# A change to a kernel

A Trainium2 kernel in raw Bass. Each change is traced through the code before it is run; then its result is given, and at the end why.

## The inputs

From the reference program:

~~~python
kernel_name = 'mk_xattn_seq_d1_seqx_r8_172d52'
_drawn_inputs = setup_inputs
def setup_inputs(seed: int=0):
    np.random.seed(seed)
    _w = jnp.asarray
    def _rec_inputs():
        import jax
        import jax.numpy as jnp
        _rk = jax.random.key(seed)
        x = 7.22e-05 + 1 * jax.random.normal(jax.random.fold_in(_rk, 1), (8, 100, 128), jnp.float32)
        _lenS = 100 - jax.random.randint(jax.random.fold_in(_rk, 7), (8,), 0, max(1, 100 // 4) + 1, jnp.int32)
        _lenS2 = 1444 - jax.random.randint(jax.random.fold_in(_rk, 8), (8,), 0, max(1, 1444 // 4) + 1, jnp.int32)
        _ctx_1024P = jax.random.normal(jax.random.fold_in(_rk, 11), (8, 16, 128), jnp.float32)
        _ctx_1024c = jax.random.dirichlet(jax.random.fold_in(_rk, 511), 0.3 * jnp.ones((16,), jnp.float32), (8, 1444))
        _ctx_1024t = jnp.einsum('bsk,bkd->bsd', _ctx_1024c, _ctx_1024P)
        _ctx_1024t = _ctx_1024t * jax.lax.rsqrt(jnp.mean(jnp.square(_ctx_1024t)) + 1e-12) * 0.953939
        ctx_1024 = 4.13588e-05 + 0.999923 * (_ctx_1024t + 0.3 * jax.random.normal(jax.random.fold_in(_rk, 611), (8, 1444, 128), jnp.float32))
        return (x, ctx_1024)
    x, ctx_1024 = _rec_inputs()
    def _L0_xattn_setup():
        import jax, jax.numpy as jnp
        import numpy as np
        N_HEAD, M_DIM, K_DIM, V_DIM = (16, 128, 64, 64)
        LN_EPS = 1e-05
        key = jax.random.key(seed)
        ks = jax.random.split(key, 10)
        B, L = (4, 256)
        q = jax.random.normal(ks[0], (B, L, M_DIM), dtype=jnp.float32)
        k = jax.random.normal(ks[1], (B, L, M_DIM), dtype=jnp.float32)
        v = jax.random.normal(ks[2], (B, L, M_DIM), dtype=jnp.float32)
        s = 1.0 / np.sqrt(M_DIM)
        W_qs = jax.random.normal(ks[3], (M_DIM, N_HEAD * K_DIM), dtype=jnp.float32) * s
        W_ks = jax.random.normal(ks[4], (M_DIM, N_HEAD * K_DIM), dtype=jnp.float32) * s
        W_vs = jax.random.normal(ks[5], (M_DIM, N_HEAD * V_DIM), dtype=jnp.float32) * s
        fc_w = jax.random.normal(ks[6], (N_HEAD * V_DIM, M_DIM), dtype=jnp.float32) * (1.0 / np.sqrt(N_HEAD * V_DIM))
        fc_b = jnp.zeros((M_DIM,), dtype=jnp.float32)
        ln_g = jnp.ones((M_DIM,), dtype=jnp.float32)
        ln_b = jnp.zeros((M_DIM,), dtype=jnp.float32)
        return {'q': q, 'k': k, 'v': v, 'W_qs': W_qs, 'W_ks': W_ks, 'W_vs': W_vs, 'fc_w': fc_w, 'fc_b': fc_b, 'ln_g': ln_g, 'ln_b': ln_b}
    _L0_xattn_all = _L0_xattn_setup()
    _L0_xattn_in = {k: v for k, v in _L0_xattn_all.items() if k in ('W_qs', 'W_ks', 'W_vs', 'fc_w', 'fc_b', 'ln_g', 'ln_b')}
    del _L0_xattn_all
    return {'x': x, 'ctx_1024': ctx_1024, 'L0_xattn_W_qs': _L0_xattn_in['W_qs'], 'L0_xattn_W_ks': _L0_xattn_in['W_ks'], 'L0_xattn_W_vs': _L0_xattn_in['W_vs'], 'L0_xattn_fc_w': _L0_xattn_in['fc_w'], 'L0_xattn_fc_b': _L0_xattn_in['fc_b'], 'L0_xattn_ln_g': _L0_xattn_in['ln_g'], 'L0_xattn_ln_b': _L0_xattn_in['ln_b']}
def setup_inputs(seed=0):
    import zlib
    import numpy as np
    out = dict(_drawn_inputs(seed))
    spreads = {'L0_xattn_fc_b': (0.0, 0.1), 'L0_xattn_ln_g': (1.0, 0.2), 'L0_xattn_ln_b': (0.0, 0.1)}
    factors = {}
    for name, (base, spread) in spreads.items():
        noise = np.random.default_rng([zlib.crc32(name.encode()), seed]).standard_normal(out[name].shape)
        drawn = base * np.exp(spread * noise) if base else spread * noise
        out[name] = jnp.asarray(drawn.astype(out[name].dtype))
    for name, factor in factors.items():
        out[name] = (out[name] * factor).astype(out[name].dtype)
    return out
~~~

## The kernel

This version passes the check below.

~~~python
from contextlib import ExitStack
import concourse.bass as bass
from concourse import mybir
F32 = mybir.dt.float32
F32R = mybir.dt.float32r
ALU = mybir.AluOpType
ACT = mybir.ActivationFunctionType
AX = mybir.AxisListType
P = 128
HEADS = 16
WARM_UP = 8
KD = 64
TEMPERATURE = float(KD) ** 0.5
LN_EPS = 1e-5
SLOTS = 12
CHUNKS = 3
CS = SLOTS // CHUNKS
QG = 4
RING = 5
TBANKS = 2
GROUPS = [range(0, 3), range(3, 6), range(6, 9), range(9, 13)]
NG = len(GROUPS)
SIDE = {3: [("q", 0)], 4: [("proj", 0)], 5: [("ctxT", 0)], 6: [("q", 1)], 8: [("ctxT", 1)], 9: [("q", 2)],
        11: [("ctxT", 2)], 12: [("q", 3)]}
NEXT = ("q", "ctxT")
PREV = ("proj",)
def cross_attention(nc, x, ctx, w_q, w_k, w_v, fc_w, fc_b, ln_g, ln_b, out):
    B, Q, D = x.shape
    K = ctx.shape[1]
    V = fc_w.shape[1]
    ROWS = HEADS * Q
    TILES = -(-ROWS // P)
    PAIRS = HEADS * KD // P
    FULL, REST = divmod(K, SLOTS)
    assert D == P and V == P and Q <= P and REST == CS and TILES == GROUPS[-1].stop
    def keys_on(c):
        return FULL + 1 if c == 0 else FULL
    WIDTH = [CS * keys_on(c) for c in range(CHUNKS)]
    START = [sum(WIDTH[:c]) for c in range(CHUNKS)]
    assert sum(WIDTH) == K and max(WIDTH) <= 512
    def rows(t):
        return min(P, ROWS - P * t)
    def group_of(t):
        return next(g for g in range(NG) if t in GROUPS[g])
    def group_rows(g):
        return sum(rows(t) for t in GROUPS[g])
    NC = CHUNKS * TILES
    QBLOCKS = HEADS // QG
    QB = QG * Q
    def q_block_of(t):
        return (P * t + rows(t) - 1) // QB
    def step_entries(t):
        scores = [("s", t + 1, c) for c in range(CHUNKS)]
        side = [(kind, t, n) for kind, n in SIDE.get(t, [])]
        return side + scores if t == TILES - 1 else scores + side
    order = [e for t in range(TILES) for e in step_entries(t)]
    short = -len(order) % RING
    rounds = [RING] * ((len(order) - short * (RING - 1)) // RING) + [RING - 1] * short
    bank_of = dict(zip(order, [bank for r in rounds for bank in range(r)], strict=True))
    early = ([("xT", 0), ("wqT", 0), ("wkT", 0), ("A", 0), ("A", 1)] + [("ctxT", c) for c in range(CHUNKS)]
             + [("q", 0)] + [("s", 0, c) for c in range(CHUNKS)]
             + [("q", 1), ("wqT", 1), ("wkT", 1), ("A", 2), ("A", 3), ("q", 2), ("q", 3), ("xT", 1)])
    LATE = {0: [("wvT", 0), ("wvT", 1)], 1: [("M", 0), ("M", 1)], 2: [("M", 2), ("M", 3)]}
    late = [e for t in LATE for e in LATE[t]]
    PRODUCT = {}
    for g in range(NG):
        each = SLOTS // len(GROUPS[g])
        for i, t in enumerate(GROUPS[g]):
            PRODUCT[t] = range(each * i, each * i + each)
    early_bank = {e: n % RING for n, e in enumerate(early)}
    def copied(e):
        return sum(f[0] not in ("s", "q", "ctxT") for f in early[:early.index(e) + 1])
    with ExitStack() as stack:
        def sb(name, shape, dt=F32):
            return stack.enter_context(nc.sbuf_tensor(name, shape, dt))
        def sem(name):
            return stack.enter_context(nc.semaphore(name))
        ident = sb("ident", [P, P])
        recip_line = nc.dram_tensor("recip_line", [NG, 512], F32, kind="Internal").ap()
        zeros = sb("zeros", [P, P])
        one = sb("one", [P, 1, 1])
        ctx_in = sb("ctx_in", [P, SLOTS, P])
        ctx_hi = sb("ctx_hi", [P, SLOTS, P], F32R)
        ctx_lo = sb("ctx_lo", [P, SLOTS, P], F32R)
        ctxT_hi = sb("ctxT_hi", [P, 2, K], F32R)
        ctxT_lo = sb("ctxT_lo", [P, 2, K], F32R)
        q_hi = sb("q_hi", [P, TILES * P], F32R)
        q_lo = sb("q_lo", [P, TILES * P], F32R)
        weights = sb("weights", [P, 2, K])
        wt_hi = [sb(f"wt_hi{i}", [P, SLOTS, group_rows(2 + i)], F32R) for i in range(2)]
        wt_lo = [sb(f"wt_lo{i}", [P, SLOTS, group_rows(2 + i)], F32R) for i in range(2)]
        mx = sb("mx", [P, TILES, CHUNKS])
        neg_max = sb("neg_max", [P, TILES])
        row_sum = sb("row_sum", [P, TILES, CHUNKS])
        total = sb("total", [P, TILES])
        recip = sb("recip", [P, TILES])
        recip_rows = sb("recip_rows", [P, P * len(GROUPS[-1])])
        attended = sb("attended", [P, ROWS])
        A = sb("A", [P, HEADS, P])
        M = sb("M", [P, HEADS, P])
        xT = sb("xT", [P, B * Q])
        x_in = sb("x_in", [Q, B, P])
        x_res = sb("x_res", [Q, B, P])
        w_in = sb("w_in", [P, HEADS * KD])
        wk_in = sb("wk_in", [P, HEADS * KD])
        wT = sb("wT", [P, PAIRS, P])
        wkT = sb("wkT", [P, PAIRS, P])
        fc_in = sb("fc_in", [P, PAIRS, P])
        rows_in = sb("rows_in", [Q, 3, P])
        y = sb("y", [Q, P])
        y_sum, y_mean, squares = sb("y_sum", [Q, 1]), sb("y_mean", [Q, 1]), sb("squares", [Q, 1])
        centred = sb("centred", [Q, P])
        z = sb("z", [Q, B, P])
        var = sb("var", [Q, B])
        std = sb("std", [Q, B])
        unused = sb("unused", [Q, 1])
        rstd = sb("rstd", [Q, B])
        ring = [stack.enter_context(nc.psum_tensor(f"ring{i}", [P, 512], F32)) for i in range(RING)]
        tbank = [stack.enter_context(nc.psum_tensor(f"tbank{i}", [P, CS, P], F32)) for i in range(TBANKS)]
        pv = stack.enter_context(nc.psum_tensor("pv", [P, 512], F32))
        ident_zeroed, ident_ready = sem("ident_zeroed"), sem("ident_ready")
        filler_set = sem("filler_set")
        x_loaded, wq_loaded, wk_loaded, wv_loaded = sem("x_loaded"), sem("wq_loaded"), sem("wk_loaded"), sem("wv_loaded")
        fc_loaded, rows_loaded, ctx_loaded = sem("fc_loaded"), sem("rows_loaded"), sem("ctx_loaded")
        zeros_set = sem("zeros_set")
        early_filled, early_copied = sem("early_filled"), sem("early_copied")
        late_filled, late_copied = sem("late_filled"), sem("late_copied")
        x_res_ready = sem("x_res_ready")
        scores_ready = sem("scores_ready")
        chunk_max = sem("chunk_max")
        max_ready = sem("max_ready")
        exp_done = sem("exp_done")
        wt_ready = sem("wt_ready")
        wt_hi_done = sem("wt_hi_done")
        wt_lo_done = sem("wt_lo_done")
        pv_done = sem("pv_done")
        total_ready = sem("total_ready")
        recip_ready = sem("recip_ready")
        recip_stored = sem("recip_stored")
        rows_spread = sem("rows_spread")
        attended_done = sem("attended_done")
        q_ready, q_hi_done, q_lo_done = sem("q_ready"), sem("q_hi_done"), sem("q_lo_done")
        ctxT_ready, ctxT_hi_done, ctxT_lo_done = sem("ctxT_ready"), sem("ctxT_hi_done"), sem("ctxT_lo_done")
        ctx_hi_done, ctx_lo_done = sem("ctx_hi_done"), sem("ctx_lo_done")
        proj_ready = sem("proj_ready")
        y_ready, mean_ready, centred_ready = sem("y_ready"), sem("mean_ready"), sem("centred_ready")
        squares_ready, z_ready = sem("squares_ready"), sem("z_ready")
        var_ready, std_ready, rstd_ready, result_ready, stored = sem("var_ready"), sem("std_ready"), sem("rstd_ready"), sem("result_ready"), sem("stored")
        def batches(eng, body):
            body(0, True, False)
            with eng.Fori(1, B - 1) as b:
                body(b, False, False)
            body(B - 1, False, True)
        def in_batch(kind, first, last):
            return not (first and kind in PREV) and not (last and kind in NEXT)
        def side_work(t, first, last):
            return [(kind, n) for kind, n in SIDE.get(t, []) if in_batch(kind, first, last)]
        def there(e, first, last):
            if e[0] == "s":
                return not (last and e[1] == TILES)
            return in_batch(e[0], first, last)
        def read_out(e, b):
            kind, t, n = e
            if kind == "s":
                return exp_done, b * NC + (CHUNKS * t + n + 1)
            if kind == "q":
                return q_lo_done, b * QBLOCKS + (QBLOCKS + n + 1)
            if kind == "ctxT":
                return ctxT_lo_done, b * CHUNKS + (CHUNKS + n + 1)
            return y_ready, b
        def early_read_out(e):
            if e[0] in ("s", "q", "ctxT"):
                n = e[2] if e[0] == "s" else e[1]
                return {"s": exp_done, "q": q_lo_done, "ctxT": ctxT_lo_done}[e[0]], n + 1
            return early_copied, copied(e)
        def bank_free(e, b, first, last):
            bank = bank_of[e]
            before = [f for f in order[:order.index(e)] if bank_of[f] == bank and there(f, first, last)]
            if before:
                return read_out(before[-1], b)
            if first:
                return early_read_out([f for f in early if early_bank[f] == bank][-1])
            return read_out([f for f in order if bank_of[f] == bank][-1], b - 1)
        block = stack.enter_context(nc.Block())
        def load_ctx(sp, b):
            sp.dma_start(ctx_in[0:FULL, :, :],
                         ctx[b, 0:SLOTS * FULL, :].rearrange("(p s) d -> p s d", s=SLOTS)).then_inc(ctx_loaded, 16)
            sp.dma_start(ctx_in[FULL:FULL + 1, 0:CS, :],
                         ctx[b, SLOTS * FULL:K, :].rearrange("(p s) d -> p s d", s=CS)).then_inc(ctx_loaded, 16)
        @block.sync
        def _(sp):
            sp.dma_start(x_in[:, :, :], x.rearrange("b q d -> q b d")).then_inc(x_loaded, 16)
            sp.dma_start(w_in[:, :], w_q).then_inc(wq_loaded, 16)
            sp.dma_start(fc_in[:, :, :], fc_w.rearrange("(n p) d -> p n d", p=P)).then_inc(fc_loaded, 16)
            sp.wait_ge(early_filled, copied(("wqT", 1)))
            sp.dma_start(w_in[:, :], w_v).then_inc(wv_loaded, 16)
            def spread_reciprocals(b, g, first):
                n = len(GROUPS[g])
                sp.wait_ge(recip_ready, b * NG + g + 1)
                sp.dma_start(recip_line[g, 0:P * n].rearrange("(p t) -> p t", t=n),
                             recip[:, GROUPS[g].start:GROUPS[g].stop]).then_inc(recip_stored, 16)
                sp.wait_ge(recip_stored, b * 16 * NG + 16 * (g + 1))
                if not (first and g == 0):
                    sp.wait_ge(attended_done, b * NG + g)
                sp.dma_start(recip_rows[:, 0:P * n], recip_line[g:g + 1, 0:P * n].broadcast_to([P, P * n]))\
                  .then_inc(rows_spread, 16)
            def body(b, first, last):
                if not last:
                    sp.wait_ge(ctx_lo_done, b * CHUNKS + CHUNKS)
                    sp.wait_ge(ctxT_ready, b * CHUNKS + CHUNKS)
                    load_ctx(sp, b + 1)
                for g in range(NG):
                    spread_reciprocals(b, g, first)
            batches(sp, body)
            sp.wait_ge(result_ready, B // 2)
            sp.dma_start(out[0:B // 2].rearrange("b q d -> q b d"), z[:, 0:B // 2, :]).then_inc(stored, 16)
            sp.wait_ge(result_ready, B)
            sp.dma_start(out[B // 2:B].rearrange("b q d -> q b d"), z[:, B // 2:B, :]).then_inc(stored, 16)
            sp.wait_ge(stored, 32)
        @block.gpsimd
        def _(pool):
            pool.memset(ident[:, :], 0.0).then_inc(ident_zeroed, 1)
            pool.wait_ge(ident_zeroed, 1)
            pool.affine_select(out=ident[:, :], in_=ident[:, :], compare_op=ALU.not_equal, fill=1.0, base=0,
                               pattern=[[-1, P]], channel_multiplier=1).then_inc(ident_ready, 1)
            pool.memset(one[:, :, :], 1.0).then_inc(filler_set, 1)
            for part in (q_hi, q_lo):
                pool.memset(part[:, ROWS:TILES * P].bitcast(F32), 0.0).then_inc(filler_set, 1)
            def body(b, first, last):
                if first:
                    pool.wait_ge(filler_set, 1)
                pool.wait_ge(ctx_loaded, b * 32 + 32)
                for c in range(CHUNKS):
                    part = (slice(0, keys_on(c)), slice(CS * c, CS * c + CS))
                    if not first:
                        pool.wait_ge(pv_done, b * NG * CHUNKS + (c + 1 - CHUNKS))
                    pool.tensor_tensor(ctx_hi[part], ctx_in[part],
                                       one[0:keys_on(c), :, :].broadcast_to([keys_on(c), CS, P]), ALU.mult).then_inc(ctx_hi_done, 1)
                    pool.wait_ge(ctx_hi_done, b * CHUNKS + c + 1)
                    pool.tensor_tensor(ctx_lo[part], ctx_in[part], ctx_hi[part].bitcast(F32), ALU.subtract)\
                        .then_inc(ctx_lo_done, 1)
                if first:
                    pool.wait_ge(x_loaded, 16)
                    pool.wait_ge(rows_loaded, 48)
                    pool.tensor_tensor(x_res[:, :, :], x_in[:, :, :],
                                       rows_in[:, 0:1, :].broadcast_to([Q, B, P]), ALU.add).then_inc(x_res_ready, 1)
            batches(pool, body)
        @block.tensor
        def _(pe):
            def scores(dst, parity, t, c):
                lhs = slice(P * t, P * t + P)
                keys = slice(START[c], START[c] + WIDTH[c])
                o = dst[:, 0:WIDTH[c]]
                pe.matmul(o, q_hi[:, lhs], ctxT_hi[:, parity, keys], start=True, stop=False)
                pe.matmul(o, q_hi[:, lhs], ctxT_lo[:, parity, keys], start=False, stop=False)
                pe.matmul(o, q_lo[:, lhs], ctxT_hi[:, parity, keys], start=False, stop=True).then_inc(scores_ready, 1)
            def transpose_ctx(dst, c):
                n = keys_on(c)
                for i in range(CS):
                    last = pe.transpose(dst[:, n * i:n * i + n], ctx_in[0:n, CS * c + i, :], ident[0:n, 0:n])
                last.then_inc(ctxT_ready, 1)
            def project_queries(dst, b, n):
                for i in range(QG):
                    last = pe.matmul(dst[:, Q * i:Q * i + Q], A[:, QG * n + i, :], xT[:, bass.ds(b * Q, Q)],
                                     start=True, stop=True)
                last.then_inc(q_ready, 1)
            def transpose_w(dst, source, n):
                for i in range(4):
                    pair = 4 * n + i
                    last = pe.transpose(dst[:, P * i:P * i + P], source[:, P * pair:P * pair + P], ident[:, :])
                return last
            def merge(dst, right, n):
                for i in range(4):
                    h = 8 * (n // 2) + 2 * i + n % 2
                    half = slice(KD * (h % 2), KD * (h % 2) + KD)
                    last = pe.matmul(dst[:, P * i:P * i + P], wT[half, h // 2, :], right[half, h // 2, :],
                                     start=True, stop=True)
                return last
            pe.wait_ge(zeros_set, 1)
            for _ in range(WARM_UP):
                pe.matmul(pv[:, 0:P], zeros[:, :], zeros[:, :], start=True, stop=True)
            pe.wait_ge(ident_ready, 1)
            for n, e in enumerate(early):
                dst = ring[early_bank[e]]
                if n >= RING:
                    pe.wait_ge(*early_read_out(early[n - RING]))
                kind = e[0]
                if kind == "xT":
                    pe.wait_ge(x_loaded, 16)
                    for i in range(B // 2):
                        last = pe.transpose(dst[:, Q * i:Q * i + Q], x_in[:, B // 2 * e[1] + i, :], ident[0:Q, 0:Q])
                    last.then_inc(early_filled, 1)
                elif kind in ("wqT", "wkT"):
                    pe.wait_ge(wq_loaded if kind == "wqT" else wk_loaded, 16)
                    transpose_w(dst, w_in if kind == "wqT" else wk_in, e[1]).then_inc(early_filled, 1)
                elif kind == "A":
                    pe.wait_ge(early_copied, copied(("wkT", e[1] // 2)))
                    merge(dst, wkT, e[1]).then_inc(early_filled, 1)
                elif kind == "ctxT":
                    pe.wait_ge(ctx_loaded, 32)
                    transpose_ctx(dst, e[1])
                elif kind == "q":
                    pe.wait_ge(early_copied, copied(("A", 2 * (e[1] // 2) + 1)))
                    project_queries(dst, 0, e[1])
                else:
                    pe.wait_ge(ctxT_lo_done, e[2] + 1)
                    pe.wait_ge(q_lo_done, 1)
                    pe.wait_ge(filler_set, 3)
                    scores(dst, 0, 0, e[2])
            def make_M(e):
                n = late.index(e)
                if n:
                    pe.wait_ge(late_copied, n)
                if e[0] == "wvT":
                    pe.wait_ge(wv_loaded, 16)
                    transpose_w(pv, w_in, e[1]).then_inc(late_filled, 1)
                else:
                    pe.wait_ge(fc_loaded, 16)
                    merge(pv, fc_in, e[1]).then_inc(late_filled, 1)
            def body(b, first, last):
                def next_scores(t, c):
                    e = ("s", t + 1, c)
                    dst = ring[bank_of[e]]
                    pe.wait_ge(*bank_free(e, b, first, last))
                    ahead = t == TILES - 1
                    tile, at = (0, b + 1) if ahead else (t + 1, b)
                    if c == 0:
                        pe.wait_ge(q_lo_done, at * 4 + q_block_of(tile) + 1)
                    if ahead:
                        pe.wait_ge(ctxT_lo_done, at * CHUNKS + c + 1)
                    scores(dst, at % 2, tile, c)
                def transpose_weights(t, c):
                    k = CHUNKS * t + c
                    n = keys_on(c)
                    dst = tbank[k % TBANKS]
                    pe.wait_ge(exp_done, b * NC + k + 1)
                    if k >= TBANKS or not first:
                        pe.wait_ge(wt_lo_done, b * NC + (k - TBANKS + 1 if k >= TBANKS else -((NC - 1 - k) % TBANKS)))
                    for i in range(CS):
                        at = START[c] + n * i
                        done = pe.transpose(dst[0:n, i, :], weights[:, t % 2, at:at + n], ident[:, :])
                    done.then_inc(wt_ready, 1)
                def side(t, kind, n):
                    dst = ring[bank_of[kind, t, n]]
                    pe.wait_ge(*bank_free((kind, t, n), b, first, last))
                    if kind == "q":
                        project_queries(dst, b + 1, n)
                    elif kind == "ctxT":
                        pe.wait_ge(ctx_loaded, b * 32 + 64)
                        transpose_ctx(dst, n)
                    else:
                        pe.wait_ge(attended_done, b * NG)
                        project_out(dst, 0, HEADS)
                def context_product(t):
                    g = group_of(t)
                    if first and g == 0:
                        return
                    slots = PRODUCT[t]
                    for s in slots:
                        c = s // CS
                        if s == slots.start or s % CS == 0:
                            pe.wait_ge(wt_lo_done, b * NC + CHUNKS * (GROUPS[g].start - 1) + c + 1)
                            if g == 1:
                                pe.wait_ge(ctx_lo_done, b * CHUNKS + c + 1)
                        if s == 0 and not (first and g == 1):
                            pe.wait_ge(attended_done, b * NG + g - 1)
                        product(g - 1 if g else NG - 1, s)
                for t in range(TILES):
                    ahead = not (last and t == TILES - 1)
                    if t == TILES - 1:
                        for kind, n in side_work(t, first, last):
                            side(t, kind, n)
                    for c in range(CHUNKS):
                        if ahead:
                            next_scores(t, c)
                        transpose_weights(t, c)
                        if first and t in LATE and c < len(LATE[t]):
                            make_M(LATE[t][c])
                    if t < TILES - 1:
                        for kind, n in side_work(t, first, last):
                            side(t, kind, n)
                    context_product(t)
            def product(g, s):
                n = keys_on(s // CS)
                w = group_rows(g)
                hi, lo = wt_hi[g % 2][0:n, s, 0:w], wt_lo[g % 2][0:n, s, 0:w]
                pe.matmul(pv[:, 0:w], ctx_hi[0:n, s, :], hi, start=(s == 0), stop=False)
                pe.matmul(pv[:, 0:w], ctx_lo[0:n, s, :], hi, start=False, stop=False)
                done = pe.matmul(pv[:, 0:w], ctx_hi[0:n, s, :], lo, start=False, stop=(s == SLOTS - 1))
                if s % CS == CS - 1:
                    done.then_inc(pv_done, 1)
            def project_out(dst, h0, h1):
                for h in range(h0, h1):
                    done = pe.matmul(dst[0:Q, 0:V], attended[:, Q * h:Q * h + Q], M[:, h, :],
                                     start=(h == 0), stop=(h == HEADS - 1))
                if h1 == HEADS:
                    done.then_inc(proj_ready, 1)
            batches(pe, body)
            for c in range(CHUNKS):
                pe.wait_ge(wt_lo_done, B * NC - CHUNKS + c + 1)
                if c == 0:
                    pe.wait_ge(attended_done, B * NG - 1)
                for s in range(CS * c, CS * c + CS):
                    product(NG - 1, s)
            pe.wait_ge(exp_done, B * NC)
            pe.wait_ge(y_ready, B - 1)
            early_heads = P * GROUPS[-1].start // Q
            project_out(ring[1], 0, early_heads)
            pe.wait_ge(attended_done, B * NG)
            project_out(ring[1], early_heads, HEADS)
        @block.scalar
        def _(act):
            act.dma_start(wk_in[:, :], w_k).then_inc(wk_loaded, 16)
            load_ctx(act, 0)
            for n, row in enumerate((fc_b, ln_g, ln_b)):
                act.dma_start(rows_in[:, n, :], row.rearrange("(a d) -> a d", a=1).broadcast_to([Q, P]))\
                  .then_inc(rows_loaded, 16)
            def exp_chunk(src, b, t, c):
                act.activation(weights[:, t % 2, START[c]:START[c] + WIDTH[c]], src[:, 0:WIDTH[c]], ACT.Exp,
                               bias=neg_max[:, t:t + 1], accum_out=row_sum[:, t, c:c + 1]).then_inc(exp_done, 1)
            def q_high(src, b, n):
                act.wait_ge(q_ready, b * 4 + n + 1)
                act.activation(q_hi[:, QB * n:QB * n + QB], src[:, 0:QB], ACT.Copy).then_inc(q_hi_done, 1)
            def ctxT_high(src, b, c):
                act.wait_ge(ctxT_ready, b * CHUNKS + c + 1)
                act.activation(ctxT_hi[:, b % 2, START[c]:START[c] + WIDTH[c]], src[:, 0:WIDTH[c]], ACT.Copy)\
                   .then_inc(ctxT_hi_done, 1)
            for n, e in enumerate(early):
                src = ring[early_bank[e]]
                if e[0] == "q":
                    q_high(src, 0, e[1])
                elif e[0] == "ctxT":
                    ctxT_high(src, 0, e[1])
                elif e[0] == "s":
                    if e[2] == 0:
                        act.wait_ge(max_ready, 1)
                    exp_chunk(src, 0, 0, e[2])
            def side(b, t, first, last):
                for kind, n in side_work(t, first, last):
                    src = ring[bank_of[kind, t, n]]
                    if kind == "q":
                        q_high(src, b + 1, n)
                    elif kind == "ctxT":
                        ctxT_high(src, b + 1, n)
            def body(b, first, last):
                for t in range(TILES):
                    g = group_of(t)
                    r = rows(t)
                    at = P * (t - GROUPS[g].start)
                    if t == TILES - 1:
                        side(b, t, first, last)
                    for c in range(CHUNKS):
                        k = CHUNKS * t + c
                        n = keys_on(c)
                        act.wait_ge(wt_ready, b * NC + k + 1)
                        if not (first and g < 2):
                            act.wait_ge(pv_done, (b * NG + (g - 2)) * CHUNKS + c + 1)
                        act.activation(wt_hi[g % 2][0:n, CS * c:CS * c + CS, at:at + r],
                                       tbank[k % TBANKS][0:n, :, 0:r], ACT.Copy).then_inc(wt_hi_done, 1)
                    if not (last and t == TILES - 1):
                        tile, bb = (0, b + 1) if t == TILES - 1 else (t + 1, b)
                        act.wait_ge(max_ready, bb * TILES + tile + 1)
                        for c in range(CHUNKS):
                            e = ("s", t + 1, c)
                            src = ring[bank_of[e]]
                            if tile == 0:
                                act.wait_ge(wt_ready, bb * NC + (c + 1 - CHUNKS))
                            exp_chunk(src, bb, tile, c)
                    if t < TILES - 1:
                        side(b, t, first, last)
            batches(act, body)
            act.activation(unused[:, :], one[0:Q, 0, :], ACT.Sqrt)
            act.wait_ge(var_ready, B)
            act.activation(std[:, :], var[:, :], ACT.Sqrt).then_inc(std_ready, 1)
        @block.vector
        def _(dve):
            def chunk_maximum(src, b, t, c):
                dve.wait_ge(scores_ready, b * NC + (CHUNKS * t + c + 1))
                dve.tensor_reduce(mx[:, t, c:c + 1], src[:, 0:WIDTH[c]], AX.X, ALU.max).then_inc(chunk_max, 1)
            def tile_maximum(b, t):
                dve.wait_ge(chunk_max, b * NC + CHUNKS * (t + 1))
                dve.tensor_reduce(neg_max[:, t:t + 1], mx[:, t, :], AX.X, ALU.max, negate=True)\
                   .then_inc(max_ready, 1)
            def q_low(src, b, n):
                part = slice(QB * n, QB * n + QB)
                dve.wait_ge(q_hi_done, b * 4 + n + 1)
                dve.tensor_tensor(q_lo[:, part], src[:, 0:QB], q_hi[:, part].bitcast(F32), ALU.subtract)\
                   .then_inc(q_lo_done, 1)
            def ctxT_low(src, b, c):
                part = slice(START[c], START[c] + WIDTH[c])
                dve.wait_ge(ctxT_hi_done, b * CHUNKS + c + 1)
                dve.tensor_tensor(ctxT_lo[:, b % 2, part], src[:, 0:WIDTH[c]],
                                  ctxT_hi[:, b % 2, part].bitcast(F32), ALU.subtract).then_inc(ctxT_lo_done, 1)
            def attend(b, g):
                w = group_rows(g)
                at = P * GROUPS[g].start
                dve.wait_ge(pv_done, (b * NG + g) * CHUNKS + CHUNKS)
                dve.wait_ge(rows_spread, b * NG * 16 + (g + 1) * 16)
                n = len(GROUPS[g])
                by_tile = recip_rows[:, 0:P * n].rearrange("p (r t) -> p t r", t=n)
                full = w // P
                done = dve.tensor_tensor(attended[:, at:at + P * full].rearrange("p (t r) -> p t r", t=full),
                                         pv[:, 0:P * full].rearrange("p (t r) -> p t r", t=full),
                                         by_tile[:, 0:full, :], ALU.mult)
                if w > P * full:
                    done = dve.tensor_tensor(attended[:, at + P * full:at + w], pv[:, P * full:w],
                                             by_tile[:, full, 0:w - P * full], ALU.mult)
                done.then_inc(attended_done, 1)
            def normalise(src, b, count):
                dve.wait_ge(proj_ready, count)
                dve.scalar_tensor_tensor(y[:, :], src[0:Q, 0:V], 1.0, x_res[:, b, :], ALU.mult, ALU.add,
                                         accum_out=y_sum[:, :]).then_inc(y_ready, 1)
                dve.wait_ge(y_ready, count)
                dve.tensor_scalar(y_mean[:, :], y_sum[:, :], 1.0 / V, None, ALU.mult).then_inc(mean_ready, 1)
                dve.wait_ge(mean_ready, count)
                dve.tensor_scalar(centred[:, :], y[:, :], y_mean[:, 0:1], None, ALU.subtract).then_inc(centred_ready, 1)
                dve.wait_ge(centred_ready, count)
                dve.scalar_tensor_tensor(y[:, :], centred[:, :], 1.0, centred[:, :], ALU.mult, ALU.mult,
                                         accum_out=squares[:, :]).then_inc(squares_ready, 1)
                dve.tensor_tensor(z[:, b, :], centred[:, :], rows_in[:, 1, :], ALU.mult).then_inc(z_ready, 1)
                dve.wait_ge(squares_ready, count)
                dve.tensor_scalar(var[:, bass.ds(b, 1)], squares[:, :], 1.0 / V, LN_EPS, ALU.mult, ALU.add)\
                   .then_inc(var_ready, 1)
            def copy_w(dst, src, n):
                return dve.tensor_copy(dst[:, 4 * n:4 * n + 4, :], src[:, :].rearrange("p (h d) -> p h d", h=4))
            def copy_merged(dst, src, n, scale):
                h = 8 * (n // 2) + n % 2
                return dve.tensor_scalar(dst[:, h:h + 7:2, :], src[:, :].rearrange("p (h d) -> p h d", h=4),
                                         scale, None, ALU.mult)
            def copy_late(e):
                dve.wait_ge(late_filled, late.index(e) + 1)
                copy = copy_w(wT, pv, e[1]) if e[0] == "wvT" else copy_merged(M, pv, e[1], 1.0)
                copy.then_inc(late_copied, 1)
            dve.memset(zeros[:, :], 0.0).then_inc(zeros_set, 1)
            for n, e in enumerate(early):
                src = ring[early_bank[e]]
                if e[0] == "q":
                    q_low(src, 0, e[1])
                elif e[0] == "ctxT":
                    ctxT_low(src, 0, e[1])
                elif e[0] == "s":
                    chunk_maximum(src, 0, 0, e[2])
                    if e[2] == CHUNKS - 1:
                        tile_maximum(0, 0)
                else:
                    dve.wait_ge(early_filled, copied(e))
                    if e[0] == "xT":
                        w = B // 2 * Q
                        copy = dve.tensor_copy(xT[:, w * e[1]:w * e[1] + w], src[:, 0:w])
                    elif e[0] == "A":
                        copy = copy_merged(A, src, e[1], 1.0 / TEMPERATURE)
                    else:
                        copy = copy_w(wT if e[0] == "wqT" else wkT, src, e[1])
                    copy.then_inc(early_copied, 1)
            def side(b, t, first, last):
                for step in [t - 1, t] if t == TILES - 1 else [t - 1] if t else []:
                    for kind, n in side_work(step, first, last):
                        src = ring[bank_of[kind, step, n]]
                        if kind == "q":
                            q_low(src, b + 1, n)
                        elif kind == "ctxT":
                            ctxT_low(src, b + 1, n)
                        else:
                            normalise(src, b - 1, b)
            def body(b, first, last):
                for t in range(TILES):
                    g = group_of(t)
                    r = rows(t)
                    at = P * (t - GROUPS[g].start)
                    if t == GROUPS[g].start:
                        if g > 1:
                            attend(b, g - 2)
                        elif not first:
                            attend(b - 1, g + NG - 2)
                    for c in range(CHUNKS):
                        if not (last and t == TILES - 1):
                            tile, bb = (0, b + 1) if t == TILES - 1 else (t + 1, b)
                            src = ring[bank_of["s", t + 1, c]]
                            chunk_maximum(src, bb, tile, c)
                            if c == CHUNKS - 1:
                                tile_maximum(bb, tile)
                        k = CHUNKS * t + c
                        n = keys_on(c)
                        hi = wt_hi[g % 2][0:n, CS * c:CS * c + CS, at:at + r]
                        dve.wait_ge(wt_hi_done, b * NC + k + 1)
                        dve.tensor_tensor(wt_lo[g % 2][0:n, CS * c:CS * c + CS, at:at + r],
                                          tbank[k % TBANKS][0:n, :, 0:r], hi.bitcast(F32), ALU.subtract)\
                           .then_inc(wt_lo_done, 1)
                        if c == 0:
                            side(b, t, first, last)
                        elif first and t in LATE:
                            copy_late(LATE[t][c - 1])
                    if t == GROUPS[g].stop - 1:
                        tiles = slice(GROUPS[g].start, GROUPS[g].stop)
                        dve.wait_ge(exp_done, b * NC + CHUNKS * GROUPS[g].stop)
                        dve.tensor_reduce(total[:, tiles], row_sum[:, tiles, :], AX.X, ALU.add).then_inc(total_ready, 1)
                        dve.wait_ge(total_ready, b * NG + g + 1)
                        dve.reciprocal(recip[:, tiles], total[:, tiles]).then_inc(recip_ready, 1)
                if first:
                    dve.wait_ge(x_res_ready, 1)
            batches(dve, body)
            attend(B - 1, NG - 2)
            attend(B - 1, NG - 1)
            normalise(ring[1], B - 1, B)
            dve.wait_ge(z_ready, B)
            dve.wait_ge(std_ready, 1)
            dve.reciprocal(rstd[:, :], std[:, :]).then_inc(rstd_ready, 1)
            dve.wait_ge(rstd_ready, 1)
            for b in range(B):
                dve.scalar_tensor_tensor(z[:, b, :], z[:, b, :], rstd[:, b:b + 1], rows_in[:, 2, :],
                                         ALU.mult, ALU.add).then_inc(result_ready, 1)
_INS = ["x", "ctx_1024", "L0_xattn_W_qs", "L0_xattn_W_ks", "L0_xattn_W_vs", "L0_xattn_fc_w", "L0_xattn_fc_b",
        "L0_xattn_ln_g", "L0_xattn_ln_b"]
def kernel(**inputs):
    import numpy as _np
    import concourse.bacc as _bacc
    from concourse import mybir as _mybir
    from concourse.bass_utils import run_bass_kernel_spmd as _run
    nc = _bacc.Bacc("TRN2", target_bir_lowering=False, num_devices=1)
    arrays, args = {}, []
    for name in _INS:
        a = _np.ascontiguousarray(inputs[name])
        arrays[f"in_{name}_dram"] = a
        args.append(nc.dram_tensor(f"in_{name}_dram", a.shape, _mybir.dt.from_np(a.dtype), kind="ExternalInput").ap())
    shape = inputs["x"].shape
    args.append(nc.dram_tensor("out_0_dram", shape, _mybir.dt.float32, kind="ExternalOutput").ap())
    cross_attention(nc, *args)
    r = _run(nc, [arrays], core_ids=[0])
    return r.results[0]["out_0_dram"]
~~~

## The check

Each version is built for the chip and then run in the instruction-level simulator with its race detector on. The run must end, and the outputs must be finite and agree with the reference within bounds. A version can fail by a data race, a semaphore race, a deadlock, NaN or inf, wrong values, a read of memory that it has not written, or a refusal by the build. The simulator fills memory that was never written with NaN and refuses most reads of bytes that still belong to an earlier tile. The race detector takes semaphore waits and drains, with what follows from them, as order. Queue order serves between TensorE's matmuls and transposes, except in the row-tile case below; on another engine it does not order a compute instruction's write after an earlier compute instruction's read, whatever the distance. It also counts as data races, when nothing orders them, two engines on one PSUM bank and 32-partition quadrant, reads included; two matmuls from different row tiles of one tiling mode into one bank and quadrant; and two Pool instructions in which different Q7 cores both read or both write the same 16 partitions, the cores being counted from each operand's start partition. A wait on an engine's compute instruction covers its earlier compute instructions. Most reads of SBUF or PSUM bytes last written under another tensor's name are refused, padding included.

## Change 1, to the kernel above

~~~diff
--- before.py
+++ after.py
@@ -67,7 +67,8 @@
         each = SLOTS // len(GROUPS[g])
         for i, t in enumerate(GROUPS[g]):
             PRODUCT[t] = range(each * i, each * i + each)
-    early_bank = {e: n % RING for n, e in enumerate(early)}
+    EARLY = RING + TBANKS + 1
+    early_bank = {e: n % EARLY for n, e in enumerate(early)}
     def copied(e):
         return sum(f[0] not in ("s", "q", "ctxT") for f in early[:early.index(e) + 1])
     with ExitStack() as stack:
@@ -118,6 +119,7 @@
         ring = [stack.enter_context(nc.psum_tensor(f"ring{i}", [P, 512], F32)) for i in range(RING)]
         tbank = [stack.enter_context(nc.psum_tensor(f"tbank{i}", [P, CS, P], F32)) for i in range(TBANKS)]
         pv = stack.enter_context(nc.psum_tensor("pv", [P, 512], F32))
+        early_banks = ring + [bank[:, :, :].rearrange("p s r -> p (s r)") for bank in tbank] + [pv]
         ident_zeroed, ident_ready = sem("ident_zeroed"), sem("ident_ready")
         filler_set = sem("filler_set")
         x_loaded, wq_loaded, wk_loaded, wv_loaded = sem("x_loaded"), sem("wq_loaded"), sem("wk_loaded"), sem("wv_loaded")
@@ -281,9 +283,9 @@
                 pe.matmul(pv[:, 0:P], zeros[:, :], zeros[:, :], start=True, stop=True)
             pe.wait_ge(ident_ready, 1)
             for n, e in enumerate(early):
-                dst = ring[early_bank[e]]
-                if n >= RING:
-                    pe.wait_ge(*early_read_out(early[n - RING]))
+                dst = early_banks[early_bank[e]]
+                if n >= EARLY:
+                    pe.wait_ge(*early_read_out(early[n - EARLY]))
                 kind = e[0]
                 if kind == "xT":
                     pe.wait_ge(x_loaded, 16)
@@ -334,7 +336,10 @@
                     n = keys_on(c)
                     dst = tbank[k % TBANKS]
                     pe.wait_ge(exp_done, b * NC + k + 1)
-                    if k >= TBANKS or not first:
+                    if first and k < TBANKS:
+                        pe.wait_ge(early_copied, copied(early[-1]))
+                        pe.wait_ge(q_lo_done, QBLOCKS)
+                    else:
                         pe.wait_ge(wt_lo_done, b * NC + (k - TBANKS + 1 if k >= TBANKS else -((NC - 1 - k) % TBANKS)))
                     for i in range(CS):
                         at = START[c] + n * i
@@ -426,7 +431,7 @@
                 act.activation(ctxT_hi[:, b % 2, START[c]:START[c] + WIDTH[c]], src[:, 0:WIDTH[c]], ACT.Copy)\
                    .then_inc(ctxT_hi_done, 1)
             for n, e in enumerate(early):
-                src = ring[early_bank[e]]
+                src = early_banks[early_bank[e]]
                 if e[0] == "q":
                     q_high(src, 0, e[1])
                 elif e[0] == "ctxT":
@@ -533,7 +538,7 @@
                 copy.then_inc(late_copied, 1)
             dve.memset(zeros[:, :], 0.0).then_inc(zeros_set, 1)
             for n, e in enumerate(early):
-                src = ring[early_bank[e]]
+                src = early_banks[early_bank[e]]
                 if e[0] == "q":
                     q_low(src, 0, e[1])
                 elif e[0] == "ctxT":
@@ -572,13 +577,14 @@
                             attend(b, g - 2)
                         elif not first:
                             attend(b - 1, g + NG - 2)
-                    for c in range(CHUNKS):
-                        if not (last and t == TILES - 1):
-                            tile, bb = (0, b + 1) if t == TILES - 1 else (t + 1, b)
-                            src = ring[bank_of["s", t + 1, c]]
-                            chunk_maximum(src, bb, tile, c)
-                            if c == CHUNKS - 1:
-                                tile_maximum(bb, tile)
+                    def next_maximum(c):
+                        if last and t == TILES - 1:
+                            return
+                        tile, bb = (0, b + 1) if t == TILES - 1 else (t + 1, b)
+                        chunk_maximum(ring[bank_of["s", t + 1, c]], bb, tile, c)
+                        if c == CHUNKS - 1:
+                            tile_maximum(bb, tile)
+                    def low_half(c):
                         k = CHUNKS * t + c
                         n = keys_on(c)
                         hi = wt_hi[g % 2][0:n, CS * c:CS * c + CS, at:at + r]
@@ -586,10 +592,17 @@
                         dve.tensor_tensor(wt_lo[g % 2][0:n, CS * c:CS * c + CS, at:at + r],
                                           tbank[k % TBANKS][0:n, :, 0:r], hi.bitcast(F32), ALU.subtract)\
                            .then_inc(wt_lo_done, 1)
-                        if c == 0:
-                            side(b, t, first, last)
-                        elif first and t in LATE:
-                            copy_late(LATE[t][c - 1])
+                    next_maximum(0)
+                    next_maximum(1)
+                    low_half(0)
+                    if first and t in LATE:
+                        copy_late(LATE[t][0])
+                    next_maximum(2)
+                    low_half(1)
+                    if first and t in LATE:
+                        copy_late(LATE[t][1])
+                    side(b, t, first, last)
+                    low_half(2)
                     if t == GROUPS[g].stop - 1:
                         tiles = slice(GROUPS[g].start, GROUPS[g].stop)
                         dve.wait_ge(exp_done, b * NC + CHUNKS * GROUPS[g].stop)
~~~

### Trace

1. Hunks in order.
- `EARLY = RING + TBANKS + 1` = 8; `early_bank` becomes n % 8.
- `early_banks` lists ring0-4, then tbank0 and tbank1 flattened to [P, 512], then pv.
- The PE early loop uses `early_banks` and waits on `early[n - EARLY]`.
- `transpose_weights`: in the first batch, k = 0 and 1 now wait on `early_copied` and `q_lo_done`.
- The ACT and DVE early loops take `src` from `early_banks`.
- The DVE body is reordered to max0, max1, low0, late copy 0, max2, low1, late copy 1, side, low2. It was max0, low0, side, max1, low1, copy, max2, low2, copy.

2. Numbers. K = 1444, FULL = 120, WIDTH = 484/480/480, TILES = 13, NC = 39, QB = 400. `early` has 20 entries: xT0, wqT0, wkT0, A0, A1, ctxT0, ctxT1, ctxT2 go to banks 0-7; q0, s0, s1, s2, q1, wqT1, wkT1, A2 go to banks 0-7; A3, q2, q3, xT1 go to banks 0-3.

3. Operand legality. Each tbank is [P, 4, 128] fp32, which is 2 KiB per partition, so the flattened view is one whole bank. The widest early output is 512 columns. Transposes and matmuls write PSUM, ACT and DVE read it, and Pool is not involved. No dtype changes, and every early read follows an early fill under the same tensor.

4. Does the PE overwrite an early bank too soon? n = 8 (q0, ring0) waits on xT0 copied. n = 13 (wqT1, tbank0) waits `ctxT_lo_done` ≥ 1; the DVE low half had waited on `ctxT_hi_done`, so ACT's read is covered too. n = 15 (A2, pv) waits `ctxT_lo_done` ≥ 3. n = 17 (q2, ring1) waits `exp_done` ≥ 1, and that exp followed `max_ready`, so DVE's maximum has also read. n = 19 waits `exp_done` ≥ 3. All ordered. Can one of these waits hang? Each names an entry at least eight earlier, and ACT and DVE consume in list order, so no.

5. Row tiles: `merge` uses half `h % 2` = n % 2, so one bank of A entries sees one row half only. A2 in pv is separated from the warm-up by ctxT2's fill and its readers, and its next neighbour is wvT0. No two row tiles meet unordered.

6. The handover to the body. tbank0 last held wqT1 and tbank1 wkT1. `pe.wait_ge(early_copied, copied(early[-1]))` covers both copies. pv last held A2, and `make_M` of wvT0 has no wait of its own at n = 0, but it stands behind that same wait in `transpose_weights(0, 0)`. Ring banks: s(1,0) waits on A3 copied, s(1,1) on `q_lo_done` ≥ 3, s(1,2) on ≥ 4, s(2,0) on xT1, s(2,1) on q1. These come from `early_bank[f] == bank` and name the real last users. For k ≥ 2 or later batches the `else` is the old expression: with b > 0, k = 0 gives b*39 and k = 1 gives b*39 - 1, the right low halves.

7. pv before the first context product. At t = 3, `transpose_weights(3, 2)` has waited `wt_lo_done` ≥ 10, which is low half (3,0). The DVE issues that after late copy 1 of t = 2, so M3 has left pv.

8. DVE reorder, t = 0. max0 needs s(1,0). max1 needs s(1,1), which the PE issues after T0 and wvT0 without asking for low0. low0 needs `wt_hi_done` from T0. Late copy 0 raises `late_copied` to 1, the value wvT1's fill waits for. max2 then needs s(1,2), issued after wvT1. T2 waits `wt_lo_done` ≥ 1, which is low0. low1, copy 1 and low2 follow. No cycle at t = 0; t = 1 and 2 have the same shape.

9. A middle trip with side work, t = 4. The side entry of step 3 is q0, drained by DVE in `side(b, 4)`, now behind max2. Does s(5,2) wait on it? The `order` indices are q0 = 12 and s(5,0..2) = 13, 14, 15. Banks repeat at a distance of 5 there, so s(5,2) (bank 0) waits on index 10, s(4,1), whose `exp_done` comes earlier. In a middle step, s(t+1,2) lies three entries after side(t-1), while the closest reuse is four. No dependence there.

10. The last tile differs: `return side + scores if t == TILES - 1` puts q3 before the scores, and `for step in [t - 1, t] if t == TILES - 1` makes DVE drain steps 11 and 12 together. Indices: s(12,0..2) = 39, 40, 41; ctxT2 = 42; q3 = 43; s(13,0..2) = 44, 45, 46. Rounds are seven of 5 and three of 4, so from index 35 the banks are 0-3 repeated: 42 is bank 3 and 46 is bank 3. Hence s(13,2) waits in `bank_free` on the read-out of ctxT2.

11. Independently, `next_scores(12, 2)` has `if ahead: pe.wait_ge(ctxT_lo_done, at * CHUNKS + c + 1)`. With b = 0, at = 1, this is `ctxT_lo_done` ≥ 6. Early entries gave 3, `side(0, 6)` gives 4 (step 5) and `side(0, 9)` gives 5 (step 8). The sixth comes from `ctxT_low` for step 11, and `side(0, 11)` covers only step 10, which is empty. So only `side(0, 12)` can supply it.

12. Where is `side(0, 12)` now? After `next_maximum(2)`. That calls `chunk_maximum(..., 1, 0, 2)`, which waits `scores_ready` ≥ 39 + 3 = 42. The 42nd increment is on the last matmul of s(13,2). The PE sits at `ctxT_lo_done` ≥ 6 before that matmul, and DVE sits at `scores_ready` ≥ 42 before the instruction that makes 6. Neither can move; no other engine increments either semaphore. Before the change, side ran after low0, ahead of max1 and max2, so the sixth increment came first.

13. Could c = 0 or 1 stop sooner? s(13,0) needs `q_lo_done` ≥ 5 (q0, done at t = 4) and `ctxT_lo_done` ≥ 4. s(13,1) needs ≥ 5, present since t = 9. Both proceed, so the stop is at c = 2 of batch 0, the unrolled `first` body. ACT then waits for T2 of tile 12, Pool on `pv_done`, SP on `ctx_lo_done` or a reciprocal.

14. Weighing. The new early banks and the handover are covered by `early_copied`, `q_lo_done`, `ctxT_lo_done` and `exp_done` waits, and no race or unwritten read appears before tile 12. The PE/DVE cycle depends on no timing and is met in the first batch. The forecast is a hang.

Verdict before the run: it deadlocks (chance of passing: 2 in 100).

### Result

The version deadlocked.

~~~text
DeadlockException: Deadlock detected!
simulate(): machine quiescent with 14 timeline(s) still parked — deadlock:
  Core 0: PE waits for DVE, DVE waits for PE.
  The program has branches, so an instruction said to be still to come may never run.
  Core 0: PE is stuck at I-962 (EventSemaphore, just before kernel.py:256): ctxT_lo_done (Sem134) is 5 and must be >= 6. DVE I-3475 (TensorTensor, kernel.py:497) would add 1, but comes 3 instructions after I-3469, where DVE is stuck; 3 more instructions would add to it.
  Core 0: DVE is stuck at I-3469 (TensorReduce,
~~~

## Trying a fix

Step 12 of the trace already found this fault. The message matches it: PE holds `ctxT_lo_done` at 5 of 6 in `next_scores(12, 2)`, and DVE is stuck at a TensorReduce, `next_maximum(2)`, three instructions before the subtraction in `side` that adds the sixth.

~~~diff
--- before.py
+++ after.py
@@ -598,9 +598,9 @@
                     if first and t in LATE:
                         copy_late(LATE[t][0])
+                    side(b, t, first, last)
                     next_maximum(2)
                     low_half(1)
                     if first and t in LATE:
                         copy_late(LATE[t][1])
-                    side(b, t, first, last)
                     low_half(2)
                     if t == GROUPS[g].stop - 1:
~~~

`side(0, 12)` now raises `ctxT_lo_done` to 6 before DVE waits for s(13,2). Its inputs, ctxT2 and q3, are issued by PE before s(13,0), and ACT reads them before the weights of tile 12, so `side` needs neither `next_maximum(2)` nor `low_half(1)`. The early banks, the first two maxima before `low_half(0)` and the late copies stay as changed. The remaining risk is a race at the PSUM handover or in later batches that the hang hid; the printed waits appear to cover both. Chance of passing: 90 in 100.

The patched version passed the check.

The pass confirms that the cycle is gone in simulation and that no race or wrong value stood behind it; the patched version was not run on a chip. The patch cures the fault and drops no wait. It moves `side` for every tile, although only tile 12 needed it, so it gives up the later place behind `next_maximum(2)` and `low_half(1)` elsewhere. A move limited to `t == TILES - 1` may also have mended it.

## Why change 1 failed

The deciding rule comes from the code: each engine's queue blocks at an unmet wait, so a read-out must not stand behind an instruction that another engine can feed only after that same read-out. Before the change, `side` ran directly after the first low half, ahead of the two later maxima, and that order protected tile 12. The Trainium skill's "Debugging Trainium Hangs" names an unsatisfiable set of semaphore waits as a cause, so a chip would hang too (not run).

The trace in hindsight. The forecast of a hang was right, and steps 10 to 12 decided it; they hold when recounted. One clause of step 6 is false: `make_M` of wvT0 does have a wait, `pe.wait_ge(wv_loaded, 16)`. That wait does not cover the copy of A2 out of pv, so the step's conclusion, that the `early_copied` wait orders it, stands. The patched version leaves the eight early banks and the `early_copied` handover untouched and passes, so in the simulator the doubts of steps 4 to 8 are settled; the chip stays untested for them. No step rested on left-out lines.

To carry over. When a read-out is moved later in one engine's queue, recount for every trip, and for any trip with its own order or waits (here the last tile) separately, whether a wait on another engine needs that read-out before that engine can feed an instruction now placed ahead of it.
